# A change to a kernel

A Trainium2 kernel in Tile for eight cores. Each change is traced through the code before it is run; then its result is given, and at the end why.

## The inputs

From the reference program:

~~~python
kernel_name = 'mk_sandwich_d1_jaxref_r4_b7be8c'
~~~

The reference program's inputs, by name, type and shape, before any split over the cores:

~~~text
L0_attn_x: bfloat16 [2, 4096, 256]
L0_attn_W_in: bfloat16 [1024, 256]
L0_attn_W_x: bfloat16 [34, 512]
L0_attn_W_dt: bfloat16 [512, 1]
L0_attn_b_dt: bfloat16 [512]
L0_attn_A_log: bfloat16 [512, 16]
L0_attn_B_bias: bfloat16 [16]
L0_attn_C_bias: bfloat16 [16]
L0_attn_B_norm_w: bfloat16 [16]
L0_attn_C_norm_w: bfloat16 [16]
L0_attn_rope_freqs: bfloat16 [8]
L0_attn_D: bfloat16 [512]
L0_attn_W_out: bfloat16 [256, 512]
L0_ffn_ln1_g: bfloat16 [256]
L0_ffn_ln1_b: bfloat16 [256]
L0_ffn_w1: bfloat16 [1024, 256]
L0_ffn_b1: bfloat16 [1024]
L0_ffn_ln2_g: bfloat16 [1024]
L0_ffn_ln2_b: bfloat16 [1024]
L0_ffn_w2: bfloat16 [256, 1024]
L0_ffn_b2: bfloat16 [256]
~~~

## The kernel

This version passes the check below. Parts that the changes do not touch are left out, as marked.

~~~python
import contextlib
import numpy as np
import concourse.bass as bass
from concourse import mybir
A = mybir.AluOpType
F = mybir.ActivationFunctionType
bf = mybir.dt.bfloat16
f32 = mybir.dt.float32
i32 = mybir.dt.int32
X = mybir.AxisListType.X
ENG = mybir.EngineType
NT = 9
NC = 1088
NP = 1090
SBS = [(0, 6), (6, 9)]
E1B = 7
HEAT = (3, 5)
HALO = [48, 24, 24, 24] + [12] * 12
DECAY = 16.7
PIECES = [(64, 576), (576, 1088), (0, 64)]
def col(t):
    return 0 if t == 0 else 64 + 128 * (t - 1)
def input_shard_spec():
    return {}
def kernel(tc, ins, outs):
    nc = tc.nc
    V, S, G, T = nc.vector, nc.scalar, nc.gpsimd, nc.tensor
# ... lines 28 to 38 left out
    P = es.enter_context(tc.sbuf_pool(name="P", bufs=1))
    DR = es.enter_context(tc.tile_pool(name="DR", bufs=1, space=bass.MemoryType.DRAM))
    QF = es.enter_context(tc.sbuf_pool(name="QF", bufs=1))
    fs = contextlib.ExitStack()
    FP = fs.enter_context(tc.sbuf_pool(name="FP", bufs=1))
    F2 = fs.enter_context(tc.sbuf_pool(name="F2", bufs=3))
    PF = fs.enter_context(tc.psum_pool(name="PF", bufs=7))
    PW = fs.enter_context(tc.psum_pool(name="PW", bufs=1))
    def mm():
        return PF.tile([128, 512], f32, name="mm", tag="mm")
    def mmb():
        return PF.tile([128, 1024], bf, name="mmb", tag="mm")
    xt = P.tile([128, NT, 256], bf, name="xt")
# ... lines 52 to 56 left out
    fl = P.tile([128, 10], f32, name="fl")
    nc.sync.dma_start(out=fl[:], in_=ftab[bass.ds(pid, 1), :, :].rearrange("o p f -> (o p) f"))
    def vec(name, n, pool=P, eng=nc.sync):
        t = pool.tile([128, n], bf, name="v_" + name)
        eng.dma_start(out=t[:], in_=ins[name][:].rearrange("(c p) -> p c", p=128))
        return t
    def bc(name, o, eng=nc.sync):
        a = ins[name][:]
        eng.dma_start(out=o, in_=a.unsqueeze(0).to_broadcast([128, a.shape[0]]))
    Alog = FP.tile([128, 4, 16], bf, name="Alog")
    nc.scalar.dma_start(out=Alog[:], in_=ins["L0_attn_A_log"][:, :].rearrange("(c p) s -> p c s", p=128))
    WinT = FP.tile([128, 2, 1024], bf, name="WinT")
    nc.scalar.dma_start_transpose(WinT[:], ins["L0_attn_W_in"][:, :])
    w1T = FP.tile([128, 2, 1024], bf, name="w1T")
    w2T = FP.tile([128, 8, 256], bf, name="w2T")
    WoT = P.tile([128, 4, 256], bf, name="WoT")
# ... lines 73 to 75 left out
    wxn = FP.tile([34, 512], bf, name="wxn")
    nc.gpsimd.dma_start(out=wxn[:], in_=ins["L0_attn_W_x"][:, :])
    wdt = FP.tile([128, 4], bf, name="wdt")
    nc.gpsimd.dma_start(out=wdt[:], in_=ins["L0_attn_W_dt"][:, :].rearrange("(c p) o -> p (c o)", p=128))
    bdt = vec("L0_attn_b_dt", 4, FP, nc.gpsimd)
    g2 = vec("L0_ffn_ln2_g", 8, FP)
    g1 = vec("L0_ffn_ln1_g", 2, FP)
    be1 = vec("L0_ffn_ln1_b", 2, FP)
    be2 = vec("L0_ffn_ln2_b", 8, FP)
    b1 = vec("L0_ffn_b1", 8, FP)
    bias32 = FP.tile([128, 32], bf, name="bias32")
    nw32 = FP.tile([128, 32], bf, name="nw32")
# ... lines 88 to 91 left out
    frq = FP.tile([128, 8], bf, name="frq")
    bc("L0_attn_rope_freqs", frq[:])
    Dd = vec("L0_attn_D", 4, FP)
    b2b = FP.tile([128, 256], bf, name="b2b")
    bc("L0_ffn_b2", b2b[:])
    ident = P.tile([128, 128], bf, name="ident")
    onesb = P.tile([128, 128], bf, name="onesb")
    V.memset(onesb[:], 1.0)
    G.affine_select(out=ident[:], in_=onesb[:], pattern=[[1, 128]], compare_op=A.is_equal, fill=0.0, base=0, channel_multiplier=-1)
    mhalf = P.tile([128, 32], f32, name="mhalf")
    V.memset(mhalf[:], -0.5)
    phalf = P.tile([128, 32], f32, name="phalf")
    V.memset(phalf[:], 0.5)
    eps5 = P.tile([128, 1], f32, name="eps5")
    V.memset(eps5[:], 1e-5)
    eps10 = P.tile([128, 1], f32, name="eps10")
    V.memset(eps10[:], 1e-10)
    onesf = P.tile([128, 128], f32, name="onesf")
    V.memset(onesf[:], 1.0)
    o512f = FP.tile([128, 128], f32, name="o512f")
    V.memset(o512f[:], 1.0 / 512)
    tri = FP.tile([128, 128], f32, name="tri")
    G.affine_select(out=tri[:], in_=onesf[:], pattern=[[1, 128]], compare_op=A.is_ge, fill=0.0, base=0, channel_multiplier=-1)
    ntop = FP.tile([128, 128], f32, name="ntop")
    V.memset(ntop[:], 0.0)
    V.memset(ntop[0:64, :], -1.0)
    o512 = FP.tile([128, 1], bf, name="o512")
    V.memset(o512[:], 1.0 / 512)
    xz = FP.tile([128, 256], bf, name="xz")
    V.memset(xz[:], 0.0)
    o1024 = P.tile([128, 128], bf, name="o1024")
    V.memset(o1024[:], 1.0 / 1024)
    xp = P.tile([128, 4, NP], bf, name="xp")
    sz = P.tile([128, 4, NP], bf, name="sz")
    dt16 = P.tile([128, 4, NP], bf, name="dt16")
    at = ax = QF.tile([128, 4, NP], bf, name="at", tag="qa")
    rr = QF.tile([128, 4, NP], bf, name="rr", tag="qb")
    rx = QF.tile([128, 4, NP], bf, name="rx", tag="qc")
    G.memset(dt16[:, :, NC:NP], 0.0)
    G.memset(rr[:, :, NC:NP], 0.0)
    mx = FP.tile([128, NT + 1], f32, name="mx")
    V.memset(mx[:, 0:1], 0.0)
    hl = P.tile([128, 64], f32, name="hl")
    V.memset(hl[:], 0.0)
    WxT = FP.tile([128, 4, 34], bf, name="WxT")
    WxB = FP.tile([128, 4, 2, 128], bf, name="WxB")
    wdtf = FP.tile([128, 4], f32, name="wdtf")
    bdtf = FP.tile([128, 4], f32, name="bdtf")
    def rpow(o, i, n, scale, eps, half, pool):
        t = pool.tile([128, 32], f32, name="rpt")
        V.tensor_scalar(t[:, 0:n], i, scale, eps, A.mult, A.add)
        G.tensor_tensor(o, t[:, 0:n], half[:, 0:n], A.pow)
    ms_ = tc.manual_schedule(engines={ENG.Activation, ENG.PE, ENG.Pool})
    ms_.__enter__()
    md_ = tc.manual_schedule(engines={ENG.DVE})
    md_.__enter__()
    warm = PW.tile([128, 512], f32, name="warm", tag="mw")
    for _ in range(22):
        T.matmul(warm[:, 0:256], o1024[:], xz[:], start=True, stop=True)
    Ac = P.tile([128, 64], f32, name="Ac")
    S.activation(Ac[:], Alog[:].rearrange("p c s -> p (c s)"), F.Exp)
    epst = FP.tile([128, 1], f32, name="epst")
    V.memset(epst[:], 1e-5)
    S.preload_act_table(F.Sqrt)
    st = FP.tile([128, NT, 6], f32, name="st")
    mv = FP.tile([128, NT, 2], f32, name="mv")
    sd = FP.tile([128, NT], f32, name="sd")
    rs = FP.tile([128, NT], f32, name="rs")
    xnT = FP.tile([128, 2, NP], bf, name="xnT")
    V.memset(mv[:, 0, :], 1.0)
    def ln_stats(g_):
        for j in g_:
            q = 64 if j == 0 else 128
            V.bn_stats(st[0:q, j, :], xt[0:q, j, :])
            if j != g_[0]:
                i = g_[g_.index(j) - 1]
                q = 64 if i == 0 else 128
                V.bn_aggr(mv[0:q, i, :], st[0:q, i, :])
        q = 64 if g_[-1] == 0 else 128
        V.bn_aggr(mv[0:q, g_[-1], :], st[0:q, g_[-1], :])
    def ln_apply(js):
        p = mmb()
        o = 0
        for j in js:
            q = 64 if j == 0 else 128
            xn = F2.tile([128, 256], bf, name="xn")
            V.tensor_scalar(xn[0:q, :], xt[0:q, j, :], mv[0:q, j, 0:1], rs[0:q, j:j + 1], A.subtract, A.mult)
            for k in range(2):
                T.transpose(p[:, k * 512 + o:k * 512 + o + q], xn[0:q, k * 128:(k + 1) * 128], ident[0:q, 0:q])
            o += q
        pv = p[:].rearrange("p (k c) -> p k c", k=2)[:, :, 0:o]
        S.activation(xnT[:, :, col(js[0]):col(js[0]) + o], pv, F.Identity)
    def proj(e0, a, b):
        n = b - a
        r = []
        if n == 64:
            p = mm()
            for e in range(4):
                for k in range(2):
                    T.matmul(p[:, e * 64:(e + 1) * 64], WinT[:, k, (e0 + e) * 128:(e0 + e + 1) * 128], xnT[:, k, a:b], start=k == 0, stop=k == 1)
            return [p]
        for e in range(4):
            p = mm()
            for k in range(2):
                T.matmul(p[:, 0:n], WinT[:, k, (e0 + e) * 128:(e0 + e + 1) * 128], xnT[:, k, a:b], start=k == 0, stop=k == 1)
            r.append(p)
        return r
    def proj1(e, a, b):
        p = mm()
        for k in range(2):
            T.matmul(p[:, 0:b - a], WinT[:, k, e * 128:(e + 1) * 128], xnT[:, k, a:b], start=k == 0, stop=k == 1)
        return p
    def psilu(ps_, dst, a, b, es_=range(4)):
        if b - a == 64:
            S.activation(dst[:, :, a:b], ps_[0][:, 0:256].rearrange("p (e n) -> p e n", e=4), F.Silu)
            return
        for e in es_:
            S.activation(dst[:, e, a:b], ps_[e][:, 0:b - a], F.Silu)
    def heat(n):
        w = mm()
        for _ in range(n):
            T.matmul(w[:, 0:256], o1024[:], xz[:], start=True, stop=True)
    absw = FP.tile([128, 4], f32, name="absw")
    def abs_sum(w, o):
        for i in range(2):
            V.tensor_reduce(absw[:, o + i:o + i + 1], w[:, i * 1024:(i + 1) * 1024], axis=X, op=A.add, apply_absolute_value=True)
    ln_stats((1, 2, 3, 4))
    S.activation(sd[:, 1:5], mv[:, 1:5, 1], F.Sqrt, bias=epst[:])
    V.bn_stats(st[:, 5, :], xt[:, 5, :])
    V.reciprocal(rs[:, 1:5], sd[:, 1:5])
    ln_apply((1, 2, 3, 4))
    pt = mmb()
# ... lines 224 to 232 left out
    V.tensor_copy(bdtf[:], bdt[:])
    V.reciprocal(rs[:, 5:9], sd[:, 5:9])
    V.reciprocal(rs[:, 0:1], sd[:, 0:1])
    V.tensor_scalar(rs[0:64, 0:1], rs[0:64, 0:1], fl[0:64, 1:2], None, A.mult)
    psilu(px0, xp, *PIECES[0], es_=(0, 1))
# ... lines 238 to 247 left out
    W1g = P.tile([128, 2, 1024], bf, name="W1g")
    W2c = P.tile([128, 8, 257], bf, name="W2c")
    b1p = P.tile([128, 8], f32, name="b1p")
    cbc = P.tile([128, 256], f32, name="cbc")
    m1s = P.tile([128, 2], f32, name="m1s")
    t1 = FP.tile([128, 2, 1024], bf, name="t1")
    t2 = P.tile([128, 8, 256], bf, name="t2")
    w2x = FP.tile([128, 8, 256], bf, name="w2x")
    thr = FP.tile([128, 4], f32, name="thr")
    diagD = P.tile([128, 4, 128], bf, name="diagD")
    def pw():
        return PW.tile([128, 512], f32, name="mw", tag="mw")
    def flat(t):
        return t[:].rearrange("p a b -> p (a b)")
    def tern(src, tmp, tn, idx, eng=V):
        eng.tensor_scalar(tmp, src, thr[:, 2 + idx:3 + idx], None, A.is_lt)
        eng.tensor_scalar(tn, src, thr[:, idx:idx + 1], None, A.is_gt)
        eng.tensor_tensor(tn, tn, tmp, A.subtract)
    be2b = FP.tile([128, 8, 128], bf, name="be2b")
    g2f = P.tile([128, 8], f32, name="g2f")
    Ddf = P.tile([128, 4], f32, name="Ddf")
    g1f = FP.tile([128, 2], f32, name="g1f")
    G.tensor_copy(be2b[:], be2[:].unsqueeze(2).to_broadcast([128, 8, 128]))
    psilu(proj(0, *PIECES[2]), xp, *PIECES[2])
    th = FP.tile([128, NC], f32, name="th")
    lam = P.tile([128, NC], bf, name="lam")
    acc = FP.tile([128, 8], f32, name="acc")
    frqf = FP.tile([128, 8], f32, name="frqf")
    RT = P.tile([128, NT, 34], bf, name="RT")
    bn = FP.tile([128, NT, 32], f32, name="bn")
    sq = FP.tile([128, NT, 32], f32, name="sq")
    ms = FP.tile([128, 2 * NT], f32, name="ms")
    r2 = FP.tile([128, 2 * NT], f32, name="r2")
    lb = lam[:].unsqueeze(1)
    def products(a, b, la, lz, eng):
        eng.tensor_tensor(at[:, :, a:b], dt16[:, :, a:b], lb[:, :, a:b].to_broadcast([128, 4, b - a]), A.mult)
        eng.tensor_tensor(rr[:, :, a:b], dt16[:, :, a:b], at[:, :, a:b], A.subtract)
    def products2(a, b, la, lz, eng):
        eng.tensor_tensor(rx[:, :, la:lz], rr[:, :, la + 1:lz + 1], xp[:, :, la:lz], A.mult)
        eng.tensor_tensor(ax[:, :, a:b], at[:, :, a:b], xp[:, :, a:b], A.mult)
    def gates(k, a, b):
        pl = mm()
        for c in range(4):
            T.matmul(pl[:, 0:b - a], WxB[:, c, 1, :], xp[:, c, a:b], start=c == 0, stop=c == 3)
        S.activation(th[:, a:b], pl[:, 0:b - a], F.Tanh, scale=0.5)
        pd = mm()
        for c in range(4):
            T.matmul(pd[:, 0:b - a], WxB[:, c, 0, :], xp[:, c, a:b], start=c == 0, stop=c == 3)
        return pd
    pds = [gates(0, *PIECES[0])]
    V.tensor_copy(Ddf[:], Dd[:])
    V.tensor_copy(g1f[:], g1[:])
    p = pw()
    T.matmul(p[:, 0:4], onesf[:], absw[:], start=True, stop=True)
    V.tensor_reduce(m1s[:], p[:, 0:4].rearrange("p (a b) -> p a b", b=2), axis=X, op=A.add)
    V.tensor_scalar(m1s[:], m1s[:], 1.0 / 262144, 1e-5, A.mult, A.max)
    V.tensor_scalar(thr[:, 0:2], m1s[:], 0.5, None, A.mult)
    V.tensor_scalar(thr[:, 2:4], m1s[:], -0.5, None, A.mult)
    V.tensor_scalar(g2f[:], g2[:], m1s[:, 1:2], None, A.mult)
    V.memset(W2c[:, :, 256:257], 1.0)
    rm1 = FP.tile([128, 1], f32, name="rm1")
    V.reciprocal(rm1[:], m1s[:, 0:1])
    tern(flat(w2T)[:, 0:1024], flat(w2x)[:, 0:1024], flat(t2)[:, 0:1024], 1, G)
    V.tensor_scalar(lam[:, 64:576], th[:, 64:576], 0.5, 0.5, A.mult, A.add)
# ... lines 312 to 314 left out
    for i, (a, b) in enumerate(PIECES):
        for c in range(4):
            S.activation(dt16[:, c, a:b], pds[i][:, 0:b - a], F.Softplus, scale=wdtf[:, c:c + 1], bias=bdtf[:, c:c + 1], **({"accum_out": acc[:, i * 4 + c:i * 4 + c + 1]} if i < 2 else {}))
    S.activation(frqf[:], frq[:], F.Softplus)
    ps = mm()
# ... lines 320 to 327 left out
    V.tensor_reduce(ms[:], sq[:].rearrange("p j (b s) -> p (j b) s", b=2), axis=X, op=A.add)
    rpow(r2[:], ms[:], 2 * NT, 1.0 / 16, float(np.finfo(np.float32).eps), mhalf, F2)
    V.tensor_tensor(bn[:], bn[:], nw32[:].unsqueeze(1).to_broadcast([128, NT, 32]), A.mult)
    pz = proj(4, *PIECES[0])
# ... lines 332 to 335 left out
    accr = FP.tile([128, 1], f32, name="accr")
    V.tensor_reduce(accr[:], acc[:], axis=X, op=A.add)
    ptot = PW.tile([128, 512], f32, name="mw", tag="mw")
# ... lines 339 to 343 left out
    win = FP.tile([128, 3, 4], f32, name="win")
    wa = FP.tile([128, 4, 16], f32, name="wa")
    worst = FP.tile([128, 1], f32, name="worst")
    isbad = FP.tile([128, 1], f32, name="isbad")
    badi = P.tile([1, 1], i32, name="badi")
# ... lines 349 to 354 left out
    tot = P.tile([128, 1], f32, name="tot")
    V.tensor_copy(tot[:], ptot[:, 0:1])
    tots = P.tile([128, 8, 1], f32, name="tots")
# ... lines 358 to 365 left out
    md = FP.tile([128, NT], f32, name="md")
# ... lines 367 to 370 left out
    pc = PW.tile([128, 512], f32, name="mw", tag="mw")
# ... lines 372 to 381 left out
    MG = float(1.5 * 2 ** 23)
    dg = P.tile([128, NT, 17, 128], bf, name="dg")
    def exact_state():
        FB = ff.enter_context(tc.sbuf_pool(name="FB", bufs=1))
        G_ = FB.tile([128, 64], f32, name="fG")
        cum0 = FB.tile([128, 1], f32, name="fcum")
        first = FB.tile([128, 1], f32, name="ffirst")
# ... lines 389 to 392 left out
        with tc.For_i(0, (me % 4) * 16, 1) as i:
            B1 = 65
            xb = FB.tile([128, 256], bf, name="fx")
            nc.sync.dma_start(out=xb[0:B1, :], in_=x[bass.ds(nc.s_assert_within((me - me % 4) * 1024 + i * 64, 0, 7104), B1), :])
            fst = FB.tile([128, 6], f32, name="fst")
            fmv = FB.tile([128, 2], f32, name="fmv")
            fr = FB.tile([128, 1], f32, name="fr")
            V.bn_stats(fst[0:B1, :], xb[0:B1, :])
            V.bn_aggr(fmv[0:B1, :], fst[0:B1, :])
            S.activation(fr[0:B1, :], fmv[0:B1, 1:2], F.Sqrt, bias=epst[0:B1, :])
            V.reciprocal(fr[0:B1, :], fr[0:B1, :])
            fxn = FB.tile([128, 256], bf, name="fxn")
            V.tensor_scalar(fxn[0:B1, :], xb[0:B1, :], fmv[0:B1, 0:1], fr[0:B1, :], A.subtract, A.mult)
# ... lines 406 to 408 left out
            fxT = FB.tile([128, 2, 128], bf, name="fxT")
# ... lines 410 to 414 left out
            fxp = FB.tile([128, 4, 128], bf, name="fxp")
# ... lines 416 to 420 left out
            fla = FB.tile([128, 128], f32, name="fla")
            S.activation(fla[:, 0:B1], p[:, 128:128 + B1], F.Tanh, scale=0.5)
            V.tensor_scalar(fla[:, 0:B1], fla[:, 0:B1], 0.5, 0.5, A.mult, A.add)
            V.tensor_tensor(fla[:, 0:1], fla[:, 0:1], first[:], A.max)
            V.memset(first[:], 0.0)
            fdt = FB.tile([128, 4, 128], bf, name="fdt")
            for c in range(4):
                S.activation(fdt[:, c, 0:B1], p[:, 0:B1], F.Softplus, scale=wdtf[:, c:c + 1], bias=bdtf[:, c:c + 1])
            fat = FB.tile([128, 4, 128], bf, name="fat")
            frr = FB.tile([128, 4, 128], bf, name="frr")
# ... lines 431 to 433 left out
            frx = FB.tile([128, 4, 64], bf, name="frx")
# ... lines 435 to 439 left out
            fwT = FB.tile([64, 512], bf, name="fwT")
# ... lines 441 to 446 left out
            fmd = FB.tile([64, 1], f32, name="fmd")
            V.tensor_copy(fmd[:], p[0:64, 16:17])
            fb = FB.tile([64, 16], f32, name="fb")
# ... lines 450 to 453 left out
            fcu = FB.tile([64, 1], f32, name="fcu")
            V.tensor_tensor(fcu[:], p[0:64, 0:1], cum0[0:64, :], A.add)
            V.tensor_tensor(cum0[:], cum0[:], p[:, 1:2], A.add)
            fsq = FB.tile([64, 16], f32, name="fsq")
            fms = FB.tile([64, 1], f32, name="fms")
            V.tensor_tensor(fsq[:], fb[:], fb[:], A.mult)
            V.tensor_reduce(fms[:], fsq[:], axis=X, op=A.add)
            V.tensor_scalar(fms[:], fms[:], 1.0 / 16, float(np.finfo(np.float32).eps), A.mult, A.add)
            G.tensor_tensor(fms[:], fms[:], mhalf[0:64, 0:1], A.pow)
            V.scalar_tensor_tensor(fb[:], fb[:], fms[:], nw32[0:64, 0:16], A.mult, A.mult)
            fan = FB.tile([64, 2, 8], f32, name="fan")
            fkk = FB.tile([64, 2, 8], f32, name="fkk")
            fsc = FB.tile([64, 2, 8], f32, name="fsc")
# ... lines 467 to 469 left out
            V.tensor_tensor(fan[:], fan[:], fkk[:], A.subtract)
            S.activation(fsc[:], fan[:], F.Sin, scale=float(2 * np.pi * (1 - 2e-7)))
            fq = [FB.tile([64, 8], f32, name=f"fq{t}") for t in range(4)]
            f2 = fb[:].rearrange("p (s t) -> p s t", t=2)
# ... lines 474 to 477 left out
            fR = FB.tile([64, 16], bf, name="fR")
# ... lines 479 to 481 left out
            fdg = FB.tile([64, 16, 64], bf, name="fdg")
            G.affine_select(out=fdg[:], in_=fR[:].unsqueeze(2).to_broadcast([64, 16, 64]), pattern=[[0, 16], [1, 64]], compare_op=A.is_equal, fill=0.0, base=0, channel_multiplier=-1)
            for c in range(4):
                fg = FB.tile([128, 16, 64], bf, name="fg")
                for h in range(2):
                    p = mm()
                    for s in range(8):
                        k = c * 16 + h * 8 + s
                        T.matmul(p[:, s * 64:(s + 1) * 64], fwT[:, c * 128:(c + 1) * 128], fdg[:, h * 8 + s, :], start=True, stop=True)
                        fE = FB.tile([128, 64], f32, name="fE")
                        S.activation(fE[:], fdt[:, c, 0:64], F.Exp, scale=Ac[:, k:k + 1])
                        V.tensor_tensor_scan(fg[:, h * 8 + s, :], fE[:], p[:, s * 64:(s + 1) * 64], G_[:, k:k + 1], A.mult, A.add)
                V.tensor_copy(G_[:, c * 16:(c + 1) * 16], fg[:, :, 63])
# ... lines 495 to 502 left out
    pmk = FP.tile([128, 8], f32, name="pmk")
    V.tensor_tensor(pmk[:], fl[:, 2:10], tots[:].rearrange("p r o -> p (r o)"), A.mult)
    off = FP.tile([128, 1], f32, name="off")
    V.tensor_reduce(off[:], pmk[:], axis=X, op=A.add)
    ang = FP.tile([128, 2, NT, 8], f32, name="ang")
    kk = FP.tile([128, 2, NT, 8], f32, name="kk")
# ... lines 509 to 512 left out
    wT = P.tile([128, NT, 512], bf, name="wT")
    rT = P.tile([128, NT, 512], bf, name="rT")
    def wt(j, p):
        q = 64 if j == 0 else 128
        js = slice(col(j), col(j) + q)
        for c in range(4):
            T.matmul(p[0:q, c * 128:(c + 1) * 128], ax[:, c, js], ident[:], start=True, stop=False)
            T.matmul(p[0:q, c * 128:(c + 1) * 128], rx[:, c, js], ident[:], start=False, stop=True)
        S.activation(wT[0:q, j, :], p[0:q, :], F.Identity)
    def rt(js, p):
        for i, j in enumerate(js):
            for c in range(4):
                T.transpose(p[:, i * 512 + c * 128:i * 512 + (c + 1) * 128], rx[:, c, col(j):col(j) + 128], ident[:])
        S.activation(rT[:, js[0]:js[0] + len(js), :].rearrange("p j d -> p (j d)"), p[:, 0:len(js) * 512], F.Identity)
    sc = FP.tile([128, 2, NT, 8], f32, name="sc")
    S.preload_act_table(F.Sin)
    S.activation(sc[:], ang[:], F.Sin, scale=float(2 * np.pi * (1 - 2e-7)))
    S.preload_act_table(F.Exp)
    for j in (1, 2, 3, 4, 5, 0):
# ... lines 532 to 534 left out
    cb = FP.tile([128, NT, 16], f32, name="cb")
# ... lines 536 to 538 left out
    m1 = FP.tile([128, NT, 2, 8], f32, name="m1")
    m2 = FP.tile([128, NT, 2, 8], f32, name="m2")
    m3 = FP.tile([128, NT, 2, 8], f32, name="m3")
    m4 = FP.tile([128, NT, 2, 8], f32, name="m4")
# ... lines 543 to 556 left out
    def diag(j, s0, s1):
        G.affine_select(out=dg[:, j, s0:s1, :], in_=RT[:, j, s0:s1].unsqueeze(2).to_broadcast([128, s1 - s0, 128]), pattern=[[0, s1 - s0], [1, 128]], compare_op=A.is_equal, fill=0.0, base=0, channel_multiplier=-1)
# ... lines 559 to 563 left out
    cbr = FP.tile([128, NT], f32, name="cbr")
# ... lines 565 to 572 left out
    cdr = DR.tile([16, 1024], bf, name="cdr")
    ct = FP.tile([16, 1024], bf, name="ct")
# ... lines 575 to 579 left out
    V.scalar_tensor_tensor(b1p[:], b1[:], rm1[:], cb1[:, 0:8], A.mult, A.add)
    V.scalar_tensor_tensor(cbc[:], cb1[:, 256:512], m1s[:, 1:2], b2b[:], A.mult, A.add)
    for s0, s1 in ((4, 8), (8, 12), (12, 17)):
        for j in range(SBS[0][1]):
# ... lines 584 to 586 left out
    Q = es.enter_context(tc.sbuf_pool(name="Q", bufs=1, reuse_waits="tile"))
    R2 = es.enter_context(tc.sbuf_pool(name="R2", bufs=2, reuse_waits="tile"))
    R3 = es.enter_context(tc.sbuf_pool(name="R3", bufs=3, reuse_waits="tile"))
    PY = es.enter_context(tc.psum_pool(name="PY", bufs=1, reuse_waits="tile"))
    PS = es.enter_context(tc.psum_pool(name="PS", bufs=2, reuse_waits="tile"))
    vs = contextlib.ExitStack()
    RE = [vs.enter_context(tc.sbuf_pool(name="RE", bufs=4, reuse_waits="tile")), None]
    PV = [vs.enter_context(tc.psum_pool(name="PV", bufs=2, reuse_waits="tile")), None]
    W0 = col(SBS[0][1])
    def banks(a, b):
        r = []
        while a < b:
            e = min(b, (a // 512 + 1) * 512)
            r.append((a, e))
            a = e
        return r
    YG = [None, None]
    pend = []
    class Block:
# ... lines 606 to 622 left out
        def load_c(self, s0):
            c = self.Cb[s0] = R2.tile([128, 4, W0 - 64], bf, name="Cb", bufs=5)
            a = self.c0 + self.m0 - 64
            nc.sync.dma_start(out=c[:, :, 0:self.nm], in_=cdr[s0:s0 + 4, a:a + self.nm].unsqueeze(0).to_broadcast([128, 4, self.nm]))
        def accumulate(self, i):
# ... lines 628 to 630 left out
            def part(*ss):
                y = self.ys[c]
                for s in ss:
                    for a, b in banks(0, nm):
                        T.matmul(y[:, a:b], ident[:], g[:, s, m0 + a:m0 + b], start=False, stop=s0 + s == 15)
            def first():
                y = self.ys[c] = PY.tile([128, 1024], f32, name="y")
                for a, b in banks(0, nm):
                    T.matmul(y[:, a:b], diagD[:, c, :], xp[:, c, c0 + m0 + a:c0 + m0 + b], start=True, stop=False)
            def second():
                y = self.ys[c]
                for j in range(self.ta, self.t1):
                    a = col(j) - c0 - m0
                    T.matmul(y[:, a:a + 128], rT[:, j, c * 128:(c + 1) * 128], dg[:, j, 16, :], start=False, stop=False)
            def done():
                self.gs.pop(i)
                V.tensor_tensor(YG[self.bi][:, c, 0:nm], self.ys[c][:, 0:nm], sz[:, c, c0 + m0:self.c1], A.mult)
            if s0 == 0:
                return [[first], [second, lambda: part(0)], [lambda: part(1)], [lambda: part(2, 3)]]
            if s0 == 12 and self.bi == 0:
                return [[], [lambda: part(0)], [lambda: part(1)], [lambda: part(2, 3), lambda: pend.append(done)]]
            if s0 == 12:
                return [[lambda: part(0)], [lambda: part(1)], [lambda: part(2)], [lambda: part(3), lambda: pend.append(done)]]
            if self.bi == 0:
                return [[], [lambda: part(0)], [lambda: part(1)], [lambda: part(2, 3)]]
            return [[lambda k=k: part(k)] for k in range(4)]
        def decay(self, k):
            bi, n = self.bi, self.n
            for t in range(self.made, self.made if self.hold else min(k + 1 + (2 if bi == 0 else E1B - 2), 64)):
                b0 = 64 - HALO[t % 16] if bi == 0 else 0
                if bi == 0:
                    E = RE[0].tile([128, W0], f32, name="E")
                else:
                    E = RE[1].tile([128, n], f32, name="E1")
                S.activation(E[:, b0:n], dt16[:, t // 16, self.c0 + b0:self.c1], F.Exp, scale=Ac[:, t:t + 1])
                self.es[t] = E
                self.made = t + 1
            return self.es.pop(k)
        def values(self, k):
            bi, c0, c, s = self.bi, self.c0, k // 16, k % 16
            cs_ = slice(c * 128, (c + 1) * 128)
            vo = 64 if bi == 0 else 0
            v = self.vs[k] = PV[bi].tile([128, 1024 if bi == 0 else 512], f32, name="v")
# ... lines 674 to 683 left out
        def group(self, i, mid, slot):
# ... lines 685 to 690 left out
            g = self.gs[i] = R3.tile([128, 4, W0], bf, name="g")
            for s in range(s0, s0 + 4):
# ... lines 693 to 697 left out
                E = self.decay(k)
# ... lines 699 to 704 left out
            if bi == 1 and i < 14:
                return
            if bi == 0:
                V.tensor_copy(hl[:, c * 16 + s0:c * 16 + s0 + 4], g[:, :, n - 1])
# ... lines 709 to 711 left out
    def tail(bi):
        yg = YG[bi]
        t0, t1 = SBS[bi]
        t0 = max(t0, 1)
        nt = t1 - t0
        npad = nt * 128
        N0 = SBS[0][1] - 1
        def small(name, *shape):
            return R2.tile([128] + list(shape), f32, name=name)
        def mm():
            return PS.tile([128, 512], f32, name="mm", tag="mm")
        xu = QF.tile([128, 2, N0, 256], f32, name="xu", tag="qb")
        x1, u = xu[:, 0], xu[:, 1]
        xm = QF.tile([128, 2, N0 * 256], bf, name="xm", tag="qc")
        x2T, mine = xm[:, 0].rearrange("p (k c) -> p k c", k=2), xm[:, 1].rearrange("p (j c) -> p j c", j=N0)
        st = small("tst", N0, 6)
        mv = small("tmv", N0, 2)
        rs = small("trs", N0)
        st2 = small("tst2", N0, 6)
        mv2 = small("tmv2", N0, 2)
        rsb = small("trsb", N0)
        nb = small("nb", N0)
        xns = R2.tile([128, N0, 256], bf, name="xns", bufs=1)
        pairs = [(j0, min(j0 + 2, nt)) for j0 in range(0, nt, 2)]
        pp = {}
        def s1(j0, j1):
            p = pp[j0] = mm()
            for j in range(j0, j1):
                o = (j - j0) * 256
                for c in range(4 if bi == 0 else 3):
                    T.matmul(p[:, o:o + 256], yg[:, c, j * 128:(j + 1) * 128], WoT[:, c, :], start=c == 0 and (bi == 0 or j == j0), stop=c == 3)
        def s1b(j0, j1):
            for j in range(j0, j1):
                o = (j - j0) * 256
                T.matmul(pp[j0][:, o:o + 256], yg[:, 3, j * 128:(j + 1) * 128], WoT[:, 3, :], start=False, stop=j == j1 - 1)
        def s2(j0, j1):
            p = pp[j0]
            for j in range(j0, j1):
                o = (j - j0) * 256
                V.bn_stats(st[:, j, :], p[:, o:o + 256])
            for j in range(j0, j1):
                V.bn_aggr(mv[:, j, :], st[:, j, :])
            if bi == 0:
                rpow(rs[:, j0:j1], mv[:, j0:j1, 1], j1 - j0, 1.0, 1e-5, mhalf, R2)
                return
            S.activation(rs[:, j0:j1], mv[:, j0:j1, 1], F.Sqrt, bias=eps5[:])
        def s3(j0, j1):
            p = pp.pop(j0)
            if bi:
                V.reciprocal(rs[:, j0:j1], rs[:, j0:j1])
            for j in range(j0, j1):
                o = (j - j0) * 256
                V.scalar_tensor_tensor(x1[:, j, :], p[:, o:o + 256], rs[:, j:j + 1], xt[:, t0 + j, :], A.mult, A.add)
            if bi == 0:
                s3b(j0, j1)
        def s3b(j0, j1):
            for j in range(j0, j1):
                V.bn_stats(st2[:, j, :], x1[:, j, :])
            for j in range(j0, j1):
                V.bn_aggr(mv2[:, j, :], st2[:, j, :])
            if bi and j0 == 0:
                S.activation(rsb[:, j0:j1], mv2[:, j0:j1, 1], F.Sqrt, scale=1.0 + 1e-5, bias=eps10[:])
            else:
                rpow(rsb[:, j0:j1], mv2[:, j0:j1, 1], j1 - j0, 1.0 + 1e-5, 1e-10, mhalf, R2)
            V.tensor_tensor(sm[:, 8, j0:j1], mv[:, j0:j1, 0], rs[:, j0:j1], A.mult)
        def s4(j0, j1):
            if bi == 0:
                V.scalar_tensor_tensor(nb[:, j0:j1], mv2[:, j0:j1, 0], -1.0, rsb[:, j0:j1], A.mult, A.mult)
        def s5(j0, j1):
            for j in range(j0, j1):
                if bi:
                    V.tensor_scalar(xns[:, j, :], x1[:, j, :], mv2[:, j, 0:1], rsb[:, j:j + 1], A.subtract, A.mult)
                else:
                    S.activation(xns[:, j, :], x1[:, j, :], F.Identity, scale=rsb[:, j:j + 1], bias=nb[:, j:j + 1])
        def s6(j0, j1):
            p = PS.tile([128, 1024], bf, name="mmb", tag="mm")
            n = (j1 - j0) * 128
            for j in range(j0, j1):
                for k in range(2):
                    T.transpose(p[:, k * 256 + (j - j0) * 128:k * 256 + (j - j0 + 1) * 128], xns[:, j, k * 128:(k + 1) * 128], ident[:])
            S.activation(x2T[:, :, j0 * 128:j1 * 128], p[:, 0:512].rearrange("p (k c) -> p k c", k=2)[:, :, 0:n], F.Identity)
        sm = R2.tile([128, 10, N0], f32, name="sm")
        def s7(j0, j1):
            for j in range(j0, j1):
                G.tensor_scalar(x1[:, j, :], x1[:, j, :], sm[:, 8, j:j + 1], None, A.subtract)
        def vv():
            return PV[1].tile([128, 512], f32, name="v")
        if bi == 0:
            order = list(zip((0, 1, 3, 5, 6, 8, 9), [s1, s2, s3, s4, s5, s6, s7]))[::-1]
            for t in range(len(pairs) + 9):
                for d, f in order:
                    if 0 <= t - d < len(pairs):
                        f(*pairs[t - d])
                yield
        else:
            for pr in pairs:
                s1(*pr)
            yield
            for pr in pairs:
                s1b(*pr)
            w = vv()
            def warm_up(n):
                for _ in range(n):
                    T.matmul(w[:], ident[:], wT[:, 1, :], start=True, stop=True)
            warm_up(18)
            for pr in pairs:
                s2(*pr)
            s3(*pairs[0])
            s3b(*pairs[0])
            S.preload_act_table(F.Gelu)
            s3(*pairs[1])
            V.reciprocal(rsb[:, 0:2], rsb[:, 0:2])
            s5(*pairs[0])
            s6(*pairs[0])
            warm_up(3)
            s3b(*pairs[1])
            s5(*pairs[1])
        a = QF.tile([128, 8, N0 * 130], bf, name="a", tag="qa")
        TW = 128 if bi == 0 else 130
        if bi:
            for j in range(nt):
                G.memset(a[:, :, j * TW + 128:j * TW + 129], 1.0)
        jk = R2.tile([128, 128], bf, name="jk")
        sq = R2.tile([128, 256], bf, name="sq", bufs=1)
        mv3 = small("mv3", N0, 2)
        st3 = small("st3", N0, 6)
        pf, pg = {}, {}
        def f1(j0, j1):
            n = (j1 - j0) * 128
            w = 512 // n
            js = slice(j0 * 128, j1 * 128)
            for h in range(0, 8, w):
                p = mm() if bi == 0 or h else vv()
                T.matmul(p[:], b1q[:], sel[:, h:h + w].unsqueeze(2).to_broadcast([128, w, n]), start=True, stop=False)
                for m in range(w):
                    for k in range(2):
                        T.matmul(p[:, m * n:(m + 1) * n], W1g[:, k, (h + m) * 128:(h + m + 1) * 128], x2T[:, k, js], start=False, stop=k == 1 and m == w - 1)
                S.activation(a[:, h:h + w, j0 * TW:j0 * TW + n], p[:].rearrange("p (m c) -> p m c", m=w), F.Gelu, scale=m1s[:, 0:1])
                if w == 2 and h == 2:
                    yield
        def f1_m(j0, j1, *ms):
            js = slice(j0 * 128, j1 * 128)
            for m in ms:
                p = vv() if m % 2 else mm()
                for k in range(2):
                    T.matmul(p[:, 0:(j1 - j0) * 128], W1g[:, k, m * 128:(m + 1) * 128], x2T[:, k, js], start=k == 0, stop=k == 1)
                S.activation(a[:, m, j0 * TW:j1 * TW].rearrange("p (j c) -> p j c", c=TW)[:, :, 0:128], p[:, 0:(j1 - j0) * 128].rearrange("p (j c) -> p j c", c=128), F.Gelu, scale=m1s[:, 0:1], bias=b1m[:, m:m + 1])
        def f2(j):
            p = pf[j] = mm()
            js = slice(j * 128, (j + 1) * 128)
            for m in range(8):
                T.matmul(p[:, 0:257], a[:, m, js], W2c[:, m, :], start=m == 0, stop=m == 7)
            for m in range(8):
                T.matmul(p[:, 384:512], a[:, m, js], a[:, m, js], start=m == 0, stop=m == 7)
        def g2(j):
            p = pg[j] = mm()
            for m in range(8):
                T.matmul(p[:, 0:129], a[:, m, j * TW:j * TW + 128], a[:, m, j * TW:j * TW + 129], start=m == 0, stop=m == 7)
            p = pf[j] = vv()
            for m in range(8):
                T.matmul(p[:, 0:256], a[:, m, j * TW:j * TW + 128], W2c[:, m, 0:256], start=m == 0, stop=m == 7)
        def g3(j):
            p = pg.pop(j)
            V.tensor_scalar(sm[:, 0, j:j + 1], p[:, 128:129], -1.0 / 1024 ** 2, None, A.mult)
            V.scalar_tensor_tensor(jk[:], p[:, 0:128], 1.0 / 1024, ident[:], A.mult, A.mult, accum_out=sm[:, 1, j:j + 1])
            V.scalar_tensor_tensor(sm[:, 3, j:j + 1], p[:, 128:129], sm[:, 0, j:j + 1], sm[:, 1, j:j + 1], A.mult, A.add)
            V.tensor_scalar(sm[:, 3, j:j + 1], sm[:, 3, j:j + 1], 0.0, 1e-5, A.max, A.add)
            if j:
                S.activation(sm[:, 4, j:j + 1], sm[:, 3, j:j + 1], F.Sqrt)
            else:
                G.tensor_tensor(sm[:, 4, j:j + 1], sm[:, 3, j:j + 1], phalf[:, 0:1], A.pow)
            G.tensor_scalar(sm[:, 2, j:j + 1], sm[:, 3, j:j + 1], 1e-5, None, A.mult)
        def g4(j):
            p = pf.pop(j)
            V.scalar_tensor_tensor(u[:, j, :], cbc[:], sm[:, 4, j:j + 1], p[:, 0:256], A.mult, A.add)
            S.activation(sq[:], u[:, j, :], F.Square, accum_out=sm[:, 5, j:j + 1])
            S.activation(sm[:, 6, j:j + 1], sm[:, 5, j:j + 1], F.Sqrt, scale=1.0 / 256, bias=sm[:, 2, j:j + 1])
        def f3(j):
            p = pf[j]
            V.tensor_scalar(sm[:, 0, j:j + 1], p[:, 256:257], -1.0 / 1024 ** 2, None, A.mult)
            V.scalar_tensor_tensor(jk[:], p[:, 384:512], 1.0 / 1024, ident[:], A.mult, A.mult, accum_out=sm[:, 1, j:j + 1])
            V.scalar_tensor_tensor(sm[:, 3, j:j + 1], p[:, 256:257], sm[:, 0, j:j + 1], sm[:, 1, j:j + 1], A.mult, A.add)
            V.tensor_scalar(sm[:, 3, j:j + 1], sm[:, 3, j:j + 1], 0.0, 1e-5, A.max, A.add)
            G.tensor_tensor(sm[:, 4, j:j + 1], sm[:, 3, j:j + 1], phalf[:, 0:1], A.pow)
        def f4(j):
            p = pf.pop(j)
            V.scalar_tensor_tensor(u[:, j, :], cbc[:], sm[:, 4, j:j + 1], p[:, 0:256], A.mult, A.add)
            V.bn_stats(st3[:, j, :], u[:, j, :])
            V.bn_aggr(mv3[:, j, :], st3[:, j, :])
            V.scalar_tensor_tensor(sm[:, 5, j:j + 1], sm[:, 3, j:j + 1], 1e-5, mv3[:, j, 1:2], A.mult, A.add)
            G.tensor_tensor(sm[:, 6, j:j + 1], sm[:, 5, j:j + 1], mhalf[:, 0:1], A.pow)
        def f5(j):
            V.scalar_tensor_tensor(mine[:, j, :], u[:, j, :], sm[:, 6, j:j + 1], x1[:, j, :], A.mult, A.add)
        if bi == 0:
            ready = []
            for j0, j1 in pairs:
                blocks[1].hold = True
                yield from f1(j0, j1)
                blocks[1].hold = False
                yield
                for j in ready:
                    f5(j)
                ready = list(range(j0, j1))
                yield
                yield
                f2(j0)
                yield
                yield
                f3(j0)
                if j0 + 1 < j1:
                    f2(j0 + 1)
                yield
                yield
                yield
                f4(j0)
                if j0 + 1 < j1:
                    f3(j0 + 1)
                    yield
                    yield
                    yield
                    f4(j0 + 1)
            for _ in range(3):
                yield
            for j in ready:
                f5(j)
            for _ in range(4):
                yield
            every = DR.tile([8, nt, 128, 256], bf, name="every")
            dst = every[:].rearrange("r j p d -> p r j d")
            with tc.collective(replica_groups=[list(range(8))], shared_outs=[every[:]], sems=1) as cc:
                (recv,) = cc.sems
                cc.remote_dma_broadcast_einops(dst, mine[:, 0:nt, :], remote_sem=recv, repeat="R p j d -> S p R j d")
                for _ in range(2):
                    yield
                cc.wait_inc(recv, 16, acquire=[every[:]])
            nc.sync.dma_start(out=out.rearrange("(r j p) d -> r (j p d)", r=8, p=128)[:, (t0 - 1) * 32768:(t1 - 1) * 32768], in_=every[:].rearrange("r j p d -> r (j p d)"))
            yield
        else:
            ov = out.rearrange("(r j p) d -> p r j d", r=8, p=128)[:, :, t0 - 1:t1 - 1, :]
            dst = dg[:, 0:3].rearrange("p j s c -> p (j s c)")[:, 0:2048 * nt].rearrange("p (j r d) -> p j r d", r=8, j=nt)
            with tc.collective(replica_groups=[list(range(8))], shared_outs=[dst], sems=nt) as cc:
                def f6(j):
                    V.reciprocal(sm[:, 6, j:j + 1], sm[:, 6, j:j + 1])
                    f5(j)
                    cc.remote_dma_broadcast_einops(dst[:, j], mine[:, j, :], remote_sem=cc.sems[j], repeat="R p d -> S p R d")
                f1_m(*pairs[0], 0, 1)
                s6(*pairs[1])
                f1_m(*pairs[0], *range(2, 8))
                for pr in pairs:
                    s7(*pr)
                for pr in pairs[1:]:
                    for _ in f1(*pr):
                        pass
                S.preload_act_table(F.Sqrt)
                for j in range(nt):
                    g2(j)
                for f, j in ((g3, 0), (g4, 0), (g3, 1), (g4, 1), (f6, 0), (g3, 2), (f6, 1), (g4, 2), (f6, 2)):
                    f(j)
                for j in range(nt):
                    cc.wait_inc(cc.sems[j], 16, acquire=[dst[:, j]])
            for j in range(nt):
                nc.sync.dma_start(out=ov[:, :, j, :], in_=dst[:, j])
    def l_diag():
        for c in range(4):
            S.activation(diagD[:, c, :], ident[:], F.Identity, scale=Ddf[:, c:c + 1])
    rm = P.tile([128, 10], f32, name="rm")
    def l_w2():
        for m in range(8):
            S.activation(t2[:, m, :], t2[:, m, :], F.Identity, scale=g2f[:, m:m + 1], accum_out=rm[:, m:m + 1])
        G.tensor_scalar(rm[:, 0:8], rm[:, 0:8], -1.0 / 256, None, A.mult)
    nmw = P.tile([128, 256], bf, name="nmw")
    def l_mean():
        p = PS.tile([128, 512], f32, name="mm", tag="mm")
        for m in range(8):
            T.matmul(p[:, 0:256], o1024[:], t2[:, m, :], start=m == 0, stop=m == 7)
        S.activation(nmw[:], p[:, 0:256], F.Identity, scale=-1.0, accum_out=rm[:, 8:9])
        G.tensor_scalar(rm[:, 8:9], rm[:, 8:9], -1.0 / 256, None, A.mult)
        G.tensor_tensor(rm[:, 0:8], rm[:, 0:8], rm[:, 8:9].to_broadcast([128, 8]), A.add)
        S.activation(cbc[:], cbc[:], F.Identity, accum_out=rm[:, 9:10])
        G.tensor_scalar(rm[:, 9:10], rm[:, 9:10], 1.0 / 256, None, A.mult)
        G.tensor_scalar(cbc[:], cbc[:], rm[:, 9:10], None, A.subtract)
    def l_w2c(m):
        p = PS.tile([128, 512], f32, name="mm", tag="mm")
        for i in range(2):
            T.matmul(p[:, i * 256:(i + 1) * 256], ident[:], t2[:, m + i, :], start=True, stop=False)
            T.matmul(p[:, i * 256:(i + 1) * 256], ident[:], nmw[:], start=False, stop=True)
        for i in range(2):
            S.activation(W2c[:, m + i, 0:256], p[:, i * 256:(i + 1) * 256], F.Identity, bias=rm[:, m + i:m + i + 1])
    def mmq(dt_=f32):
        return PS.tile([128, 512 if dt_ is f32 else 1024], dt_, name="mmq", tag="mm")
    late = {q: [] for q in range(16)}
    late[0] = [l_diag, lambda: rt((1, 2), mmq(bf))]
    late[1] = [lambda: rt((3, 4), mmq(bf)), lambda: rt((5,), mmq(bf))]
    b1h = P.tile([128, 16], bf, name="b1h")
    b1q = P.tile([128, 128], bf, name="b1q")
    sel = P.tile([128, 8], bf, name="sel")
    b1m = P.tile([128, 8], f32, name="b1m")
    def l_b1():
        G.tensor_scalar(b1m[:], b1p[:], m1s[:, 0:1], None, A.mult)
        G.tensor_copy(b1h[:, 0:8], b1p[:])
        G.tensor_tensor(b1h[:, 8:16], b1p[:], b1h[:, 0:8], A.subtract)
        G.memset(b1q[:], 0.0)
        G.memset(sel[:], 0.0)
        G.tensor_tensor(sel[0:16, :], ident[0:16, 0:8], ident[0:16, 8:16], A.add)
    def l_b1q():
        p = mmq(bf)
        T.transpose(p[0:16, 0:128], b1h[:], ident[:])
        S.activation(b1q[0:16, :], p[0:16, 0:128], F.Identity)
    late[2].append(l_b1)
    late[9].append(l_b1q)
    late[3].append(l_w2)
    late[4].append(l_mean)
    for m in range(0, 8, 2):
        late[5 + m // 2].append(lambda m=m: l_w2c(m))
    prod = []
    def late_mul(out, x0, x1):
        return lambda: G.tensor_tensor(out, x0, x1, A.mult)
    e0, e1 = col(SBS[1][0]), NC
    for h in range(2):
        hs = slice(2 * h, 2 * h + 2)
        prod.append(late_mul(at[:, hs, e0 + 1:e1], dt16[:, hs, e0 + 1:e1], lb[:, :, e0 + 1:e1].to_broadcast([128, 2, e1 - e0 - 1])))
        prod.append(lambda hs=hs: G.tensor_tensor(rr[:, hs, e0 + 1:e1], dt16[:, hs, e0 + 1:e1], at[:, hs, e0 + 1:e1], A.subtract))
        prod.append(late_mul(rx[:, hs, e0:e1], rr[:, hs, e0 + 1:e1 + 1], xp[:, hs, e0:e1]))
        prod.append(late_mul(ax[:, hs, e0 + 1:e1], at[:, hs, e0 + 1:e1], xp[:, hs, e0 + 1:e1]))
    for q, f in enumerate(prod):
        late[3 + q].append(f)
    for i, j in enumerate(range(*SBS[1])):
        late[12 + i].append(lambda j=j: wt(j, mmq()))
    RTf = P.tile([128, 3, 17], f32, name="RTf")
    late[0].append(lambda: G.tensor_copy(RTf[:], RT[:, SBS[1][0]:, 0:17]))
    def adiag(i):
        j, s_ = i // 17, i % 17
        S.activation(dg[:, SBS[1][0] + j, s_, :], ident[:], F.Identity, scale=RTf[:, j, s_:s_ + 1])
    ad = list(range(51))
    late[14].append(lambda: rt((6, 7), mmq(bf)))
    late[15].append(lambda: rt((8,), mmq(bf)))
    blocks = [Block(0), Block(1)]
    YG[0] = Q.tile([128, 4, col(SBS[0][1]) - 64], bf, name="yg0")
    YG[1] = Q.tile([128, 4, NC - col(SBS[1][0])], bf, name="yg1")
    with contextlib.nullcontext():
        side = [iter(())]
        def slot():
            next(side[0], None)
        todo = []
        for q in range(32):
            blk, i = blocks[q // 16], q % 16
            if q == 16:
                vs.close()
                RE[1] = es.enter_context(tc.sbuf_pool(name="RE1", bufs=E1B, reuse_waits="tile"))
                PV[1] = es.enter_context(tc.psum_pool(name="PV1", bufs=4, reuse_waits="tile"))
            if q >= 2:
                todo += blocks[(q - 2) // 16].accumulate((q - 2) % 16)
            def mid(k):
                while pend:
                    pend.pop(0)()
                if ad and q >= 2:
                    adiag(ad.pop(0))
                for _ in range(2 if q >= 18 and k == 0 else 1):
                    if todo:
                        for f in todo.pop(0):
                            f()
                if q == 18 and k == 0:
                    side[0] = tail(0)
            blk.group(i, mid, slot)
            for f in late.get(q, ()):
                f()
        for _ in side[0]:
            pass
        todo += blocks[1].accumulate(14)
        todo[-1].append(lambda: last.append(tail(1)))
        todo[-1].append(lambda: next(last[0]))
# ... lines 1083 to 1091 left out
        with tc.manual_schedule(engines={ENG.DVE}):
            for _ in last[0]:
                pass
    ms_.__exit__(None, None, None)
    es.close()
~~~

## The check

Each version is built for the chip and then run in the instruction-level simulator with its race detector on. The run must end, and the outputs must be finite and agree with the reference within bounds. A version can fail by a data race, a semaphore race, a deadlock, NaN or inf, wrong values, a read of memory that it has not written, or a refusal by the build. The simulator fills memory that was never written with NaN and refuses most reads of bytes that still belong to an earlier tile. Tile gives a tile its slot at its first write; tiles of one tag take their slots in the order in which the code first writes them, while other ready work may be reordered; a deadlock over slots is found when the kernel is built.

## Change 1, to the kernel above

~~~diff
--- before.py
+++ after.py
@@ -836,12 +836,12 @@
         mv3 = small("mv3", N0, 2)
         st3 = small("st3", N0, 6)
         pf, pg = {}, {}
-        def f1(j0, j1):
+        def f1(j0, j1, hs=range(8)):
             n = (j1 - j0) * 128
             w = 512 // n
             js = slice(j0 * 128, j1 * 128)
-            for h in range(0, 8, w):
-                p = mm() if bi == 0 or h else vv()
+            for h in hs[::w]:
+                p = mm() if bi == 0 or h % 4 else vv()
                 T.matmul(p[:], b1q[:], sel[:, h:h + w].unsqueeze(2).to_broadcast([128, w, n]), start=True, stop=False)
                 for m in range(w):
                     for k in range(2):
@@ -884,6 +884,12 @@
         def g4(j):
             p = pf.pop(j)
             V.scalar_tensor_tensor(u[:, j, :], cbc[:], sm[:, 4, j:j + 1], p[:, 0:256], A.mult, A.add)
+            if j == 0:
+                V.bn_stats(st3[:, j, :], u[:, j, :])
+                V.bn_aggr(mv3[:, j, :], st3[:, j, :])
+                V.tensor_tensor(sm[:, 5, j:j + 1], sm[:, 2, j:j + 1], mv3[:, j, 1:2], A.add)
+                G.tensor_tensor(sm[:, 6, j:j + 1], sm[:, 5, j:j + 1], mhalf[:, 0:1], A.pow)
+                return
             S.activation(sq[:], u[:, j, :], F.Square, accum_out=sm[:, 5, j:j + 1])
             S.activation(sm[:, 6, j:j + 1], sm[:, 5, j:j + 1], F.Sqrt, scale=1.0 / 256, bias=sm[:, 2, j:j + 1])
         def f3(j):
@@ -951,21 +957,25 @@
             dst = dg[:, 0:3].rearrange("p j s c -> p (j s c)")[:, 0:2048 * nt].rearrange("p (j r d) -> p j r d", r=8, j=nt)
             with tc.collective(replica_groups=[list(range(8))], shared_outs=[dst], sems=nt) as cc:
                 def f6(j):
-                    V.reciprocal(sm[:, 6, j:j + 1], sm[:, 6, j:j + 1])
+                    if j:
+                        V.reciprocal(sm[:, 6, j:j + 1], sm[:, 6, j:j + 1])
                     f5(j)
                     cc.remote_dma_broadcast_einops(dst[:, j], mine[:, j, :], remote_sem=cc.sems[j], repeat="R p d -> S p R d")
                 f1_m(*pairs[0], 0, 1)
                 s6(*pairs[1])
-                f1_m(*pairs[0], *range(2, 8))
+                for _ in f1(*pairs[0], range(2, 8)):
+                    pass
                 for pr in pairs:
                     s7(*pr)
-                for pr in pairs[1:]:
-                    for _ in f1(*pr):
-                        pass
+                for _ in f1(*pairs[1], range(4)):
+                    pass
+                g2(0)
+                for _ in f1(*pairs[1], range(4, 8)):
+                    pass
                 S.preload_act_table(F.Sqrt)
-                for j in range(nt):
+                for j in range(1, nt):
                     g2(j)
-                for f, j in ((g3, 0), (g4, 0), (g3, 1), (g4, 1), (f6, 0), (g3, 2), (f6, 1), (g4, 2), (f6, 2)):
+                for f, j in ((g3, 0), (g4, 0), (g3, 1), (f6, 0), (g4, 1), (g3, 2), (f6, 1), (g4, 2), (f6, 2)):
                     f(j)
                 for j in range(nt):
                     cc.wait_inc(cc.sems[j], 16, acquire=[dst[:, j]])
~~~

### Trace

1. The diff, hunk by hunk.
 - `f1` gains `hs=range(8)`, loops over `hs[::w]`, and for block 1 chooses `vv()` (PV1, tag of `v`, 4 slots) when `h % 4 == 0`, otherwise `mm()` (PS, tag "mm", 2 slots).
 - `g4(0)` takes a variance path: `st3`, `mv3`, `sm` rows 2, 5 and 6, a Pool pow, and an early return.
 - `f6(0)` skips the reciprocal.
 - `f1_m(*pairs[0], *range(2, 8))` becomes `f1(*pairs[0], range(2, 8))`.
 - `f1(*pairs[1])` is split into `range(4)` and `range(4, 8)`, with `g2(0)` in between.
 - The later loop runs `g2` for j = 1, 2, and `(f6, 0)` moves ahead of `(g4, 1)`.

2. Shapes for block 1. `SBS[1] = (6, 9)`, so t0 = 6, nt = 3 and pairs = [(0, 2), (2, 3)]. N0 = SBS[0][1] - 1 = 5. `a` is [128, 8, 650] and TW = 130. Tile j holds its tokens at columns 130j to 130j+127, and its ones column is 130j+128, that is 128, 258 and 388. Columns 129 and 259 are never read in the earlier version.

3. `f1` loop trips.
 - For pairs[0]: n = 256, w = 512 // 256 = 2, and `range(2, 8)[::2]` gives h = 2, 4, 6. `h % 4` is 2, 0, 2, so the tiles are mm, vv, mm.
 - For pairs[1]: n = 128, w = 4. `range(4)[::4]` gives h = 0 and `range(4, 8)[::4]` gives h = 4, both vv.
 - All eight rows are covered: rows 0 and 1 by `f1_m`, rows 2 to 7 by the three trips. The `yield` at h = 2 with w = 2 is consumed by the `for _ in ...: pass`.

4. Bias and scale in `f1` against `f1_m`. `f1` starts the bank with `b1q` times the selector over all 512 columns, accumulates W1g·x2T, then applies Gelu with scale `m1s`. `f1_m` adds `b1m = b1p * m1s` after the scale. The two agree, up to the hi/lo split in `b1h`. The first matmul has `start=True` over the full bank and the rest accumulate, so the accumulation rule in the Trainium skill's PSUM page is respected. `x2T[:, k, 0:256]` comes from `s6(*pairs[0])`. This place is sound.

5. Does `f1`'s output land where `g2` reads? The write line is unchanged: `S.activation(a[:, h:h + w, j0 * TW:j0 * TW + n], p[:].rearrange("p (m c) -> p m c", m=w), F.Gelu, ...)`. With j0 = 0 and n = 256 it writes columns 0 to 255 contiguously for rows h and h+1. The line it replaces, in `f1_m`, used `a[:, m, j0 * TW:j1 * TW].rearrange("p (j c) -> p j c", c=TW)[:, :, 0:128]`, which writes 0 to 127 and 130 to 257. The 130 pitch is therefore lost for rows 2 to 7.
 - Column 128 held the ones from `G.memset(a[:, :, j * TW + 128:j * TW + 129], 1.0)`. It is overwritten by token 128's Gelu in rows 2 to 7.
 - Tile 1's tokens are shifted: column 130 holds token 130 instead of token 128.
 - Columns 256 and 257 of rows 2 to 7 have no writer. The memsets touch 128, 258 and 388, and pairs[1] writes from 260 to 387.

6. Who reads those bytes? `g2(0)` reads columns 0 to 127 and 0 to 128. All are written, but column 128 is wrong, so the row sum taken from `p[:, 128:129]` is corrupted though finite. `g2(1)` uses `a[:, m, 130:258]` as stationary and `a[:, m, 130:259]` as moving for m = 0 to 7. From m = 2 on it reads columns 256 and 257, which this tile never received. On pairs[1], w = 4 and n = 128, so `260:388` is right and `g2(2)` is unaffected.

7. What lies in columns 256 and 257? `a` takes tag "qa", one slot, after `at`/`ax` and after block 0's `a`. Block 0's tile, with TW = 128, wrote columns 0 to 639 of each row, so the bytes at 256 and 257 hold that earlier tile's Gelu output. They still belong to an earlier tile, and the check refuses such a read. No earlier write by the new tile rescues them: only `G.memset`, `f1_m` for rows 0 and 1, and `f1` write `a`.

8. Slots, for a deadlock met at build. In PS, `pg[0]` takes one slot and the two `f1(*pairs[1])` trips take none, because both use vv. `pg[1]` takes the other slot and `pg[2]` waits for `g3(0)`, which needs only `pg[0]` and Pool/Vector work. In PV1 the later tiles are h = 0, `pf[0]`, h = 4, `pf[1]`, `pf[2]`. The two Gelu tiles are freed by their ACTIVATEs, so `pf[0]`, `pf[1]` and `pf[2]` held together fit in 4 slots. No cycle appears.

9. `g4(0)` operands. `sm[:, 2, 0:1]` is written in `g3(0)` by Pool as 1e-5 times row 3, before `V.tensor_tensor` reads it. `u[:, 0, :]` is written just above, `bn_aggr` fills `mv3[:, 0, 1:2]`, and the Pool pow with `mhalf` works entirely in SBUF, so Pool's ban on PSUM is respected. Row 6 then holds the reciprocal root already, which matches the skipped reciprocal in `f6(0)`. Each hand-off crosses engines through tile accesses that Tile orders.

10. Collective order. The broadcasts are still issued j = 0, 1, 2, each on its own semaphore `cc.sems[j]`, and the waits of 16 are unchanged. Moving `(f6, 0)` before `(g4, 1)` keeps `f5(0)` after `g4(0)`. No semaphore shift arises.

11. Weighing. The layout fault in step 5 is certain on every schedule. Its first detectable effect is the `g2(1)` read of columns 256 and 257 for rows 2 to 7, which stops the run before any output is compared. The shifted tokens and spoiled ones column would give wrong values if the run went on. The forecast is a read of another tile's leftover bytes, with wrong values as the alternative.

Verdict before the run: it reads memory that it has not written, or goes out of bounds (chance of passing: 3 in 100).

### Result

The version read memory that it had not written, or went out of bounds.

~~~text
concourse.bass_interp.WorkerFailure: Worker process crashed during simulation: 1 (exit code 1), 2 (exit code 1), 4 (exit code 1), 5 (exit code 1), 6 (exit code 1), 7 (exit code 1), 8 (exit code 1)
Worker 1 raised RuntimeError: Attempt to read data for sbuf tensor a_3936 (id: 424) accessed memory that's potentially conflicting with
- a_3041 (line 829, id: 361)
(The other workers' errors are in this exception's `raised`, and on stderr.)
~~~

## Trying a fix

Steps 5 to 7 found this fault. Worker 1's `a_3936` (id 424) is block 1's `a`; `a_3041` (line 829, id 361) is likely block 0's, the tag's earlier holder. The repair must give `f1` the `TW` pitch; its single ACTIVATE serves both blocks.

~~~diff
--- before.py
+++ after.py
@@ -847,5 +847,5 @@
                     for k in range(2):
                         T.matmul(p[:, m * n:(m + 1) * n], W1g[:, k, (h + m) * 128:(h + m + 1) * 128], x2T[:, k, js], start=False, stop=k == 1 and m == w - 1)
-                S.activation(a[:, h:h + w, j0 * TW:j0 * TW + n], p[:].rearrange("p (m c) -> p m c", m=w), F.Gelu, scale=m1s[:, 0:1])
+                S.activation(a[:, h:h + w, j0 * TW:j1 * TW].rearrange("p m (j c) -> p m j c", c=TW)[:, :, :, 0:128], p[:].rearrange("p (m j c) -> p m j c", m=w, c=128), F.Gelu, scale=m1s[:, 0:1])
                 if w == 2 and h == 2:
                     yield
~~~

For pairs[0], rows 2 to 7 now receive columns 0 to 127 and 130 to 257, so the ones column 128 survives and `g2(1)` reads only written bytes. Block 0 has `TW` 128 and keeps its addresses. The new risk is an ACTIVATE with three free dimensions, of sizes 2, 2 and 128, which should fit. PSUM slots are unchanged at 2 and 4, and the variance path of `g4(0)` looks sound, so a hidden second fault is unlikely. Chance of passing: 88 in 100.

The patched version passed the check.

The pass confirms that `f1` at the `TW` pitch closes the refused read, and that an ACTIVATE with three free dimensions builds and runs; the patched version was not run on a chip. It cures the fault, adds no order, and gives up no part of the change. One ACTIVATE per tile inside `f1` would be another mend. The new variance path and the order of `g2(0)` and `f6(0)` passed only together with it.

## Why change 1 failed

The deciding rule is the check's: most reads of bytes that still belong to an earlier tile are refused, and so is this one by `g2(1)`'s matmuls. Before the change, `f1_m` wrote both tiles of pairs[0] at the `TW` pitch, and in block 1 `f1` served only the one-tile pair, where a contiguous write is right. By the code a chip would be harmed too (not run): shifted tokens, a spoiled row sum and stale columns give wrong outputs.

The trace in hindsight. The forecast was right. Step 5 decided it, by setting the contiguous write against the 130 pitch; steps 6 and 7 carried it to `g2(1)` and to block 0's leftover bytes, and all three hold. The doubt left in step 11, stale read or wrong values first, is settled by the message. The spoiled ones column and the shifted tokens come from the same line, and the patched version lacks both. The places that steps 4, 8, 9 and 10 found sound stay in the patched version, and it passes.

To carry over. When a helper is called with a wider range or on another block, recompute its output slice under that block's tile pitch, and check that every column the next matmul reads, padding and ones columns included, has a writer in this tile.
